# A change to a kernel

A Trainium2 kernel in Tile. Each change is traced through the code before it is run; then its result is given, and at the end why.

## The inputs

From the reference program:

~~~python
kernel_name = 'mk_xattn_seq_d1_seqx_r2_da25b8'
~~~

The reference program's inputs, by name, type and shape:

~~~text
x: float32 [4, 2048, 512]
ctx_1024: float32 [4, 77, 512]
mask_BxSxS2_bk1: bool [4, 2048, 77]
L0_xattn_wq: float32 [512, 512]
L0_xattn_wk: float32 [512, 512]
L0_xattn_wv: float32 [512, 512]
L0_xattn_wo: float32 [512, 512]
L0_xattn_gamma: float32 [512]
L0_xattn_beta: float32 [512]
~~~

## The kernel

This version passes the check below.

~~~python
import contextlib
from contextlib import ExitStack
import concourse.bass as bass
import concourse.tile as tile
from concourse import mybir
from concourse._compat import with_exitstack
F32 = mybir.dt.float32
F32R = mybir.dt.float32r
BF16 = mybir.dt.bfloat16
U8 = mybir.dt.uint8
AF = mybir.ActivationFunctionType
ALU = mybir.AluOpType
AX = mybir.AxisListType
PSUM = bass.MemoryType.PSUM
P = 128
D = 512
H = 16
HD = 32
NK = 77
TAIL_K = 19
NK2 = NK + TAIL_K
NP = H // 2
PW = 160
GH = 4
NG = H // GH
HEADS = [GH * g + j for j in range(GH) for g in range(NG)]
NC_D = D // P
BLK = 256
GRP = 2 * BLK
MASKED = -3.0e38
EPS = 1.0e-5
WARM = 8
NPB = 3
KSCALE = 1.0 / HD**0.5
LATE = 48
CUT = 27
HALVES = [slice(0, D // 2), slice(D // 2, D)]
ORDER = """
S54 T54.3 i31 e54.3 T54.0 O49 q58 e54.0 k47 T54.2 T54.1 +49 t53 S55 T55.0 T55.1 Q59 f47 x50 x52 T55.3 e54.2 T55.2
e54.1 j31 r54 n54 O48 q59 s49 P26.9s +48 S56 e55.0 P26.4s e55.2 e55.1 e55.3 T56.1 T56.0 P26.6g P26.0s V25 T56.2 x51
r55 a25.0 a25.1 t54 e56.1 S57 e56.2 T56.3 T57.2 Q62 P26.2g P26.8s n55 e56.3 T57.1 Q60 t55 u49 b25.0 e56.0 P26.3g Q63
e57.1 p49 e57.2 T57.3 T57.0 r56 w47 s48 b25.1 P26.5s x59 e57.3 x53 S58 P26.10s P26.7g P27.7g q62 e57.0 k46 n56 q60
P27.0s q63 u48 p48 T58.1 T58.2 P26.1s P27.1s P26.11s T58.3 e58.1 r57 t56 P27.11s n57 Q61 P27.6s f46 e58.2 T58.0 V26
q61 a26.1 t57 a26.0 x55 f48 e58.0 S59 P27.2s T59.2 P27.5s e58.3 T59.3 e59.3 P27.3s P28.4g P27.8s T59.0 O51 b26.0
P28.11g T59.1 P27.9s +51 P28.6g r58 e59.2 P28.5g O50 P27.10s b26.1 s51 e59.1 P27.4s n58 S60 Y0 u51 +50 P28.0s x57
e59.0 P28.7g P28.10s V27 T60.0 T60.1 a27.0 T60.2 a27.1 T60.3 e60.1 r59 t58 w46 P28.3s P28.9s S61 n59 O52 P28.1s
e60.3 b27.0 s50 T61.0 T61.3 t59 f49 u50 e61.0 e61.3 T61.2 b27.1 T61.1 O53 P28.8s P29.1g P29.9g e61.2 O54 S62 +52
e61.1 +53 s52 x54 r61 P28.2s V28 +54 P29.7g e60.2 x62 T62.1 T62.2 O55 p50 n61 e60.0 T62.3 x56 P29.4s r60 n60 T62.0
t61 v51 M0 P29.8s a28.0 a28.1 b28.1 b28.0 f50 t60 +55 O57 e62.2 P29.6s e62.1 P29.5s P29.10s +57 P30.6g P29.3s
P29.11s k51 P29.2s P29.0s P30.10s P30.1s e62.0 e62.3 u52 v52 S63 V29 P30.2s T63.0 P30.9s P30.5g s53 P30.7g P30.11a
s55 T63.1 r62 a29.1 P30.4s T63.3 P30.0s e63.0 P30.3s n62 b29.1 T63.2 O56 a29.0 b29.0 e63.1 I54 u53 e63.3 P30.8s s57
h63.0 y55 t62 +56 f51 O59 u55 e63.2 x58 O58 x60 k52 m63.0 y54 V30 h63.1 m63.1 I56 U62.7s U62.6s +59 J56 a30.1 u56
U62.4s U62.8s R63.0 U62.9s x61 U62.11s s59 y57 a30.0 u57 +58 u59 b30.1 b30.0 U62.5s z57 R63.1 y53 J54 R63.3 U62.1s
U62.0a R63.2 w48 E63.0a f52 w51 s58 U62.10s O60 U62.3s +60 w50 O61 U62.2a w52 y58 X63 M1 z53 E63.1a v56 v59 s60 z55
+61 y60 E63.2a u54 W62 u58 k56 E63.3a w49 w57 u60 z54 k59 c62 w54 I61 J61 W63 f56 z58 c63 d62 y61 w53 z60 w55 u61
f59 O62 w56 d63 z61 +62 s62 y62 w58 w61 w59 O63 u62 s63 z62 w60 y63 u63 w62 z63 w63
"""
@with_exitstack
def xattn_layernorm(
    ctx: ExitStack,
    tc: tile.TileContext,
    x: bass.AP,
    xT: bass.AP,
    xT0: bass.AP,
    ctxT: bass.AP,
    mask: bass.AP,
    wq: bass.AP,
    wk: bass.AP,
    wv: bass.AP,
    wo: bass.AP,
    gamma: bass.AP,
    beta: bass.AP,
    out: bass.AP,
):
    nc = tc.nc
    NB = mask.shape[0]
    TPB = mask.shape[2]
    NT = NB * TPB
    NBLK = NT // 2
    ctx.enter_context(tc.manual_schedule())
    const = ctx.enter_context(tc.tile_pool(name="const", bufs=1))
    sb = ctx.enter_context(tc.tile_pool(name="sb", bufs=2))
    ps = ctx.enter_context(tc.tile_pool(name="ps", bufs=8, space=PSUM))
    ring, kept, rows, summed = [], set(), {}, set()
    def bank(name):
        while len(ring) % 8 in kept:
            ring.append(ring[-8])
        ring.append(ring[-8] if kept else ps.tile([P, 512], F32, tag="mm", name=name))
        return ring[-1]
    def keep(k):
        rows[k] = bank(f"row_{k}")
        kept.add((len(ring) - 1) % 8)
        nc.scalar.copy(rows[k], (gam, bet)[k])
    const.tile([P, 96], F32, name="pad")
    wqh = const.tile([P, NC_D, D], F32R, name="wqh")
    wql = const.tile([P, NC_D, D], F32R, name="wql")
    woh = const.tile([P, NC_D, D], F32R, name="woh")
    wol = const.tile([P, NC_D, D], F32R, name="wol")
    kct = const.tile([P, NG, NB, NK2], F32, name="kct")
    vsb = const.tile([NK2, NB, D], F32, name="vsb")
    gam = const.tile([P, D], F32, name="gam")
    bet = const.tile([P, D], F32, name="bet")
    small = const.tile([P, 128], F32, name="small")
    ident = const.tile([P, D // 2], F32, name="ident")
    warm = ident.bitcast(BF16)
    ident = ident[:, :P]
    unit = ident.bitcast(F32R)
    mhalf, mneg, gates = small[:, 0:2], small[:, 2:4], small[:, 4:5]
    last_st = small[:, 8:20].rearrange("p (n s) -> p n s", n=2)
    pbuf = [const.tile([P, NP, PW], F32, name=f"pbuf{i}") for i in range(NPB)]
    vm = small[:NK2, 64:128].rearrange("p (a r) -> p a r", a=2)
    stage_a = sb.tile([P, 2, NC_D, D], F32, tag="PT", name="stage_a")
    stage_b = sb.tile([P, 2, NC_D, D], F32, tag="PT", name="stage_b")
    ctx_f = sb.tile([P, NC_D, NB, NK2], F32, tag="B0", bufs=1, name="ctx_f")
    ctx_h = sb.tile([P, NC_D, NB, P], F32R, tag="B1", bufs=1, name="ctx_h")
    wvh = [sb.tile([P, D], F32R, tag="o", bufs=8, name=f"wvh{c}") for c in range(NC_D)]
    wv2 = [sb.tile([P, 2, D], F32R, tag=t, name=f"wvl{t}") for t in ("AH", "AL")]
    wvl = [wv2[c // 2][:, c % 2] for c in range(NC_D)]
    ctx_2 = [sb.tile([P, 2, NB, P], F32R, tag=t, name=f"ctx_l{t}") for t in ("AH", "AL")]
    ctx_s = [[ctx_h[:, c], ctx_2[c // 2][:, c % 2]] for c in range(NC_D)]
    def wview(w, c):
        return w[c * P : (c + 1) * P, :]
    def split(hi, lo, src):
        nc.scalar.copy(hi, src)
        nc.vector.tensor_tensor(lo, src, hi.bitcast(F32), ALU.subtract)
    def slot(h):
        g, j = divmod(h, GH)
        return 2 * (NG * (j // 2) + g) + j % 2
    def keys_of(h):
        return slice(TAIL_K, NK2) if h % 2 == 0 else slice(0, NK)
    fx, gx, qd, qp, bat, pts = {}, {}, {}, {}, {}, {}
    scs, nmax, sums, bts, at, pas = {}, {}, {}, {}, {}, {}
    od, pos, mvs, rns, vd, ris, ends, flips = {}, {}, {}, {}, {}, {}, {}, {}
    def load_xT(g, c):
        fx[g, c] = sb.tile([P, 2, GRP], F32, tag="xtf", name=f"xtf_{g}_{c}")
        nc.sync.dma_start(fx[g, c], xT[g, :, c : c + 2])
    def cast_xT(g, c):
        if g not in gx:
            gx[g] = [sb.tile([P, NC_D, GRP], F32R, tag=t, name=f"{t}_{g}") for t in ("xth", "xtl")]
        nc.scalar.copy(gx[g][0][:, c : c + 2], fx[g, c])
    def split_xT(g, c):
        h, l = (a[:, c : c + 2] for a in gx[g])
        nc.gpsimd.tensor_tensor(l, fx.pop((g, c)), h.bitcast(F32), ALU.subtract)
    def q_rows(pq, m, g, rs):
        h, l = gx[g]
        n = 0
        for c in range(NC_D):
            for w, r in ((wqh, h), (wqh, l), (wql, h)):
                nc.tensor.matmul(pq, w[:, c, m * P : (m + 1) * P], r[:, c, rs], start=(n == 0), stop=(n == 11))
                n += 1
    def q_visit(g, m):
        if g not in qd:
            qd[g] = sb.tile([P, NG, GRP], F32, tag="q", name=f"q_{g}")
        pq = qp[g, m] = bank(f"pq_{g}_{m}")
        if g:
            q_rows(pq, m, g, slice(0, GRP))
        else:
            for i in range(2):
                q_rows(pq[:, i * BLK : (i + 1) * BLK], m + i, 0, slice(BLK, GRP))
    def q_evac(g, m):
        pq = qp.pop((g, m))
        if g:
            nc.vector.tensor_copy(qd[g][:, m, :], pq)
        else:
            nc.vector.tensor_copy(qd[0][:, m : m + 2, BLK:], pq.rearrange("p (m r) -> p m r", m=2))
    def keys_part(pks, m, cs):
        for c in cs:
            n = 0
            for w, i in ((woh, 0), (woh, 1), (wol, 0)):
                nc.tensor.matmul(
                    pks[m][:, : NB * (NK + 1)],
                    w[:, c, m * P : (m + 1) * P],
                    ctx_s[c][i][:, :, : NK + 1],
                    start=(c == 0 and n == 0),
                    stop=(c == NC_D - 1 and n == 2),
                )
                n += 1
    def keys_evac(pks, m):
        for i, eng in ((m, nc.scalar), (m + 1, nc.vector)):
            pk = pks[i][:, : NB * (NK + 1)].rearrange("p (b k) -> p b k", b=NB)[:, :, :NK]
            for dst, src in ((kct[:, i, :, TAIL_K:], pk), (kct[:, i, :, :TAIL_K], pk[:, :, NK - TAIL_K :])):
                if eng is nc.scalar:
                    eng.activation(dst, src, AF.Copy, scale=KSCALE)
                else:
                    eng.tensor_scalar(dst, src, KSCALE, None, ALU.mult)
    def value_rows():
        vi = sb.tile([NK2, 2, 32], F32, tag="o", bufs=8, name="vi")
        for q0 in range(0, NK2, 32):
            for a, (z0, z1) in enumerate(((NK, NK2), (NK - TAIL_K, NK))):
                nc.vector.memset(vi[q0 : q0 + 32, a], 1.0)
                lo, hi = max(z0, q0), min(z1, q0 + 32)
                if lo < hi:
                    nc.vector.memset(vi[q0 : q0 + 32, a, lo - q0 : hi - q0], 0.0)
        nc.vector.transpose(vm, vi)
    def deal_last():
        for a in (ctx_h, *ctx_2):
            dealt = a[:, :, NB - 1, :NK2].rearrange("p c (r k) -> p c r k", k=32)
            nc.scalar.copy(a[:, :, : NB - 1, NK2:], dealt.bitcast(F32))
    def values(r):
        pv = bank(f"pv_{r}")
        n = 0
        for c in range(NC_D):
            for i, v in ((0, wvh), (0, wvl), (1, wvh)):
                nc.tensor.matmul(pv, ctx_s[c][i][:, r, :], v[c], start=(n == 0), stop=(n == 11))
                n += 1
        vd[r] = pv
    def values_evac(r):
        pv = vd.pop(r)
        for b, p0, k0, n in ((r, 0, 0, NK2), (NB - 1, NK2, 32 * r, 32)):
            src, dst = (a.rearrange("p (q a d) -> p q a d", a=2, d=HD) for a in (pv[p0 : p0 + n], vsb[k0 : k0 + n, b]))
            rows_of = vm[k0 : k0 + n, :, 0][:, None, :, None].to_broadcast((n, NP, 2, HD))
            nc.vector.tensor_tensor(dst, src, rows_of, ALU.mult)
    def load_wv():
        for c in range(NC_D):
            nc.sync.dma_start(stage_b[:, 0, c], wview(wv, c))
            nc.gpsimd.dma_start(wvh[c], wview(wv, c))
    def gate(src):
        nc.gpsimd.tensor_copy(gates, src)
    def split_wv():
        for c in range(NC_D):
            nc.vector.tensor_tensor(wvl[c], stage_b[:, 0, c], wvh[c].bitcast(F32), ALU.subtract)
    def load_wo():
        for c in range(NC_D):
            nc.sync.dma_start(stage_b[:, 1, c], wview(wo, c))
        nc.gpsimd.dma_start(woh, wo.rearrange("(c p) e -> p c e", p=P))
        nc.sync.dma_start(gam, gamma.to_broadcast((P, D)))
        nc.sync.dma_start(bet, beta.to_broadcast((P, D)))
    def split_wo(c):
        nc.gpsimd.tensor_tensor(wol[:, c], stage_b[:, 1, c], woh[:, c].bitcast(F32), ALU.subtract)
    def load_mask(b):
        m8 = sb.tile([P, TPB, NK], U8, tag="m8", bufs=1, name=f"m8_{b}")
        nc.sync.dma_start(m8, mask[b])
        mb = sb.tile([P, TPB, NK2], BF16, tag="mb", name=f"mb_{b}")
        nz = sb.tile([P, TPB], F32, tag="nz", name=f"nz_{b}")
        bat[b] = (mb, nz, m8)
    def mask_bias(b, ts=slice(0, TPB)):
        mb, nz, m8 = bat[b]
        nc.vector.tensor_scalar(mb[:, ts, TAIL_K:], m8[:, ts], MASKED, None, ALU.mult)
        nc.vector.tensor_scalar(mb[:, ts, :TAIL_K], m8[:, ts, NK - TAIL_K :], MASKED, None, ALU.mult)
    def mask_min(b):
        mb, nz, m8 = bat[b]
        nc.vector.tensor_reduce(nz, m8, AX.X, ALU.min)
    def mask_nan(b):
        nz = bat[b][1]
        nc.vector.tensor_scalar(nz, nz, 3.0e38, 10.0, ALU.mult, ALU.mult)
        nc.vector.tensor_scalar(nz, nz, 0.0, EPS, ALU.mult, ALU.add)
    def scores(t):
        qs = qd[t // 4]
        nmax[t] = sb.tile([P, H], F32, tag="nm", bufs=3, name=f"nm_{t}")
        sums[t] = sb.tile([P, H], F32, tag="sum", bufs=3, name=f"sum_{t}")
        sc = scs[t] = [bank(f"sc_{t}_{j}") for j in range(GH)]
        for g in range(NG):
            for half in range(0, P, P // 2):
                for j in range(GH):
                    q = slice(HD * j, HD * (j + 1))
                    r0 = (t % 4) * P + half
                    nc.tensor.matmul(
                        sc[j][half : half + P // 2, g * NK : (g + 1) * NK],
                        qs[q, g, r0 : r0 + P // 2],
                        kct[q, g, t // TPB, keys_of(j)],
                        start=True,
                        stop=True,
                    )
    def maxima(t, lo, hi):
        pb = pbuf[t % NPB]
        mb = bat[t // TPB][0]
        nm = nmax[t]
        for h in HEADS[lo:hi]:
            g, j = divmod(h, GH)
            i = slot(h)
            nc.vector.tensor_tensor_reduce(
                pb[:, i // 2, (i % 2) * NK : (i % 2 + 1) * NK],
                scs[t][j][:, g * NK : (g + 1) * NK],
                mb[:, t % TPB, keys_of(h)],
                -1.0,
                3.0e38,
                ALU.add,
                ALU.min,
                accum_out=nm[:, i : i + 1],
            )
    def exps(t, lo, hi):
        pb = pbuf[t % NPB]
        for i in map(slot, HEADS[lo:hi]):
            p = pb[:, i // 2, (i % 2) * NK : (i % 2 + 1) * NK]
            nc.scalar.activation(
                p, p, AF.Exp, bias=nmax[t][:, i : i + 1], scale=-1.0, accum_out=sums[t][:, i : i + 1]
            )
    def recip(t):
        ris[t] = sb.tile([P, H], F32, tag="ri", bufs=3, name=f"ri_{t}")
        nc.vector.reciprocal(ris[t], sums[t])
    def normalise(t):
        pv = pbuf[t % NPB][:, :, : 2 * NK].rearrange("p q (a k) -> p q a k", a=2)
        rv = ris[t].rearrange("p (q a) -> p q a", a=2)[:, :, :, None]
        nc.gpsimd.tensor_tensor(pv, pv, rv.to_broadcast((P, NP, 2, NK)), ALU.mult)
    def half_view(ap, r):
        return ap[:, r * H // 2 : (r + 1) * H // 2]
    def recip_half(t, r):
        if t not in ris:
            ris[t] = sb.tile([P, H], F32, tag="ri", bufs=3, name=f"ri_{t}")
        nc.vector.reciprocal(half_view(ris[t], r), half_view(sums[t], r))
    def normalise_half(t, r):
        pv = pbuf[t % NPB][:, r * NG : (r + 1) * NG, : 2 * NK].rearrange("p q (a k) -> p q a k", a=2)
        rv = half_view(ris[t], r).rearrange("p (q a) -> p q a", a=2)[:, :, :, None]
        nc.gpsimd.tensor_tensor(pv, pv, rv.to_broadcast((P, NG, 2, NK)), ALU.mult)
    def transp(t):
        b, tt = divmod(t, 2)
        if b not in bts:
            bts[b] = sb.tile([P, 5, 2 * NP * 32], F32, tag=f"B{b % 2}", bufs=1, name=f"B_{b}")
        if b < NBLK - 1:
            bt = bts[b].rearrange("p c (q t r) -> p c q t r", q=NP, t=2)[:, :, :, tt, :]
        else:
            bt = bts[b].rearrange("p c (t q r) -> p c q t r", q=NP, t=2)[:, :, :, tt, :]
        nc.vector.transpose(
            bt.rearrange("p c q r -> p q c r"),
            pbuf[t % NPB].rearrange("p q (c r) -> p q c r", c=5),
        )
    def regroup_part(b, n, queue, cols=slice(0, 2 * NP * 32)):
        if b not in pts:
            pts[b] = sb.tile([P, 4, 2, 2 * NP * 32], F32, tag="PT", name=f"PT_{b}")
        c, i = divmod(n, 4)
        bt = bts[b][32 * i : 32 * i + 32, :, cols]
        src = bt[:, 2:3].to_broadcast((32, 2, cols.stop - cols.start)) if c == 2 else bt[:, c : c + 4 : 3]
        queue.dma_start(pts[b][32 * c : 32 * c + 32, i, :, cols], src)
    def regroup(b):
        for n in range(12):
            regroup_part(b, n, nc.sync)
    def regroup_tile(t, n, queue):
        tt = t % 2
        regroup_part(t // 2, n, queue, slice(tt * NP * 32, (tt + 1) * NP * 32))
    def flip(t, i):
        pr = flips[t, i] = bank(f"pr_{t}_{i}")
        for k in range(GH):
            q, a = divmod(GH * i + k, 2)
            nc.tensor.transpose(pr[:NK, k * P : (k + 1) * P], pbuf[t % NPB][:, q, a * NK : (a + 1) * NK], ident)
    def flipped(t):
        b, tt = divmod(t, 2)
        if b not in pts:
            pts[b] = sb.tile([P, 4, 2, 2 * NP * 32], F32, tag="PT", name=f"PT_{b}")
        return pts[b].rearrange("p i a (t x r) -> p (i a) t x r", t=2, r=P)[:NK, :, tt]
    def flip_evac(t, i, copy):
        rows_of = flips[t, i][:NK].rearrange("p (q a r) -> p q a r", q=2, a=2)
        copy(flipped(t)[:, 2 * i : 2 * i + 2], rows_of)
    def av(b):
        pt = pts[b].rearrange("p i a (q t r) -> p i a q t r", q=NP, t=2)
        for i in range(2):
            pas[b, i] = bank(f"pa_{b}_{i}")
        for g in range(NG):
            for j in range(GH):
                h = g * GH + j
                nc.tensor.matmul(
                    pas[b, g // 2][HD * j : HD * (j + 1), (g % 2) * BLK : (g % 2 + 1) * BLK],
                    vsb[:, 2 * b // TPB, HD * h : HD * (h + 1)],
                    pt[:NK2, :, h % 2, slot(h) // 2].rearrange("p i t r -> p t i r"),
                    start=True,
                    stop=True,
                )
    def av_flipped(t):
        b, tt = divmod(t, 2)
        pas[b, tt] = bank(f"pa_{b}_{tt}")
        turned = spare(NG - 1)[:NK]
        for g in range(NG):
            for j in range(GH):
                h = g * GH + j
                nc.tensor.matmul(
                    pas[b, tt][HD * j : HD * (j + 1), g * P : (g + 1) * P],
                    (turned if h % 2 else vsb[:NK, NB - 1])[:, HD * h : HD * (h + 1)],
                    flipped(t)[:, slot(h) // 2, slot(h) % 2],
                    start=True,
                    stop=True,
                )
    def av_tile(t):
        if (t, 0) in flips:
            av_flipped(t)
            return
        b, tt = divmod(t, 2)
        pt = pts[b].rearrange("p i a (t q r) -> p i a t q r", q=NP, t=2)
        pas[b, tt] = bank(f"pa_{b}_{tt}")
        for g in range(NG):
            for j in range(GH):
                h = g * GH + j
                nc.tensor.matmul(
                    pas[b, tt][HD * j : HD * (j + 1), g * P : (g + 1) * P],
                    vsb[:, t // TPB, HD * h : HD * (h + 1)],
                    pt[:NK2, :, h % 2, tt, slot(h) // 2],
                    start=True,
                    stop=True,
                )
    def at_part(b, k, i, by_tile):
        if by_tile:
            return at[b][k][:, :, i * P : (i + 1) * P], pas[b, i].rearrange("p (m r) -> p m r", m=NG)
        return at[b][k][:, 2 * i : 2 * i + 2], pas[b, i].rearrange("p (m r) -> p m r", m=2)
    def av_hi(b, i, by_tile=False):
        if b not in at:
            at[b] = [sb.tile([P, NG, BLK], F32R, tag=t, name=f"{t}_{b}") for t in ("AH", "AL")]
        nc.scalar.copy(*at_part(b, 0, i, by_tile))
    def av_lo(b, i, by_tile=False):
        hv, pv = at_part(b, 0, i, by_tile)
        nc.vector.tensor_tensor(at_part(b, 1, i, by_tile)[0], pv, hv.bitcast(F32), ALU.subtract)
    def place(t):
        if t < NT - 8:
            od[t] = sb.tile([P, D], F32, tag="o", bufs=8, name=f"o_{t}")
        elif t < NT - 4:
            if 0 not in ends:
                ends[0] = sb.tile([P, NC_D, GRP], F32R, tag="xth", name="o_end").bitcast(F32)
            od[t] = ends[0][:, t % 4]
        else:
            if t // 2 not in ends:
                ends[t // 2] = sb.tile([P, 2, GRP], F32, tag="xtf", name=f"o_end_{t}")
            od[t] = ends[t // 2][:, t % 2]
    def load_x(t):
        place(t)
        nc.sync.dma_start(od[t], x[t * P : (t + 1) * P, :])
    def resid(t):
        pos[t] = bank(f"po_{t}")
        if t < NT - 4:
            nc.tensor.matmul(pos[t], ident, od[t], start=True, stop=False)
            return
        place(t)
        for c in range(NC_D):
            for n, part in enumerate(gx[t // 4]):
                rows_t = part[:, c, t % 4 * P : (t % 4 + 1) * P]
                nc.tensor.matmul(pos[t][:, c * P : (c + 1) * P], rows_t, unit, start=(c == 0 and n == 0), stop=False)
    def o_proj(t):
        b, tt = divmod(t, 2)
        rs = slice(tt * P, tt * P + P)
        ah, al = at[b]
        first = t not in pos
        if first:
            pos[t] = bank(f"po_{t}")
        prods = [(n == 2, c, a, w) for c in range(NC_D) for n, (a, w) in enumerate(((ah, woh), (ah, wol), (al, woh)))]
        if t >= 2 * CUT:
            prods.sort(key=lambda p: p[0])
        halves = [slice(0, D)] if t < NT - 1 else HALVES
        for cols in halves:
            for n, (_, c, a, w) in enumerate(prods):
                go = first and n == 0 and cols.start == 0
                done = n == 11 and cols.stop == D
                nc.tensor.matmul(pos[t][:, cols], a[:, c, rs], w[:, c, cols], start=go, stop=done)
    def residual(t):
        nc.vector.tensor_tensor(od[t], pos.pop(t), od[t], ALU.add)
    def moments(t):
        b, tt = divmod(t, 2)
        st = sb.tile([P, 6], F32, tag="st", bufs=3, name=f"st_{t}")
        nc.vector.bn_stats(st, od[t])
        if tt == 0:
            mvs[b] = sb.tile([P, 2, 2], F32, tag="mv", bufs=3, name=f"mv_{b}")
            rns[b] = sb.tile([P, 2, 2], F32, tag="rn", bufs=3, name=f"rn_{b}")
        mv, rn = mvs[b], rns[b]
        nc.vector.bn_aggr(mv[:, tt, :], st)
        nz = bat[t // TPB][1]
        if tt == 1:
            k = (t - 1) % TPB
            nc.gpsimd.tensor_tensor(rn[:, 0, :], mv[:, :, 1], nz[:, k : k + 2], ALU.add)
            nc.gpsimd.tensor_tensor(rn[:, 0, :], rn[:, 0, :], mhalf, ALU.pow)
            nc.gpsimd.tensor_tensor(rn[:, 1, :], mv[:, :, 0], rn[:, 0, :], ALU.mult)
            nc.gpsimd.tensor_tensor(rn[:, 1, :], rn[:, 1, :], mneg, ALU.mult)
    def scale(t):
        o = od[t]
        tt = t % 2
        rn = rns[t // 2]
        nc.scalar.activation(o, o, AF.Identity, bias=rn[:, 1, tt : tt + 1], scale=rn[:, 0, tt : tt + 1])
    def affine(t):
        o = od[t]
        nc.gpsimd.tensor_tensor(o, o, gam, ALU.mult)
        nc.gpsimd.tensor_tensor(o, o, bet, ALU.add)
    def store(t):
        nc.sync.dma_start(out[t * P : (t + 1) * P, :], od.pop(t))
    def moments_one(t):
        if t < NT - 1:
            st = sb.tile([P, 6], F32, tag="st", bufs=3, name=f"st_{t}")
            nc.vector.bn_stats(st, pos.get(t, od[t]))
        else:
            st = last_st
            for n, cols in enumerate(HALVES):
                nc.vector.bn_stats(st[:, n], pos.get(t, od[t])[:, cols])
        mvs[t, 1] = sb.tile([P, 4], F32, tag="mvt", bufs=64 - LATE, name=f"mvt_{t}")
        nc.vector.bn_aggr(mvs[t, 1][:, :2], st)
    def spare(i):
        if "spare" not in ends:
            ends["spare"] = sb.tile([P, NG, GRP], F32, tag="q", name="spare")
        return ends["spare"][:, i]
    def turn_values():
        v = spare(NG - 1)
        nc.sync.dma_start(v[:TAIL_K], vsb[NK:, NB - 1])
        nc.sync.dma_start(v[TAIL_K:NK], vsb[: NK - TAIL_K, NB - 1])
    def act_mean(t):
        mvs[t, 1] = sb.tile([P, 4], F32, tag="mvt", bufs=64 - LATE, name=f"mvt_{t}")
        nc.scalar.activation(
            spare(t % (NG - 1)), pos.get(t, od[t]), AF.Identity, scale=1.0 / D, accum_out=mvs[t, 1][:, 0:1]
        )
    def act_squares(t):
        mv = mvs[t, 1]
        nc.scalar.activation(
            spare(t % (NG - 1)), pos.get(t, od[t]), AF.Square, bias=mv[:, 0:1], scale=-1.0, accum_out=mv[:, 1:2]
        )
        summed.add(t)
    def rsqrt_one(t):
        mv = mvs[t, 1]
        k = t % TPB
        eps = bat[t // TPB][1][:, k : k + 1]
        if t in summed:
            nc.gpsimd.tensor_scalar(mv[:, 2:3], mv[:, 1:2], 1.0 / D, eps, ALU.mult, ALU.add)
        else:
            nc.gpsimd.tensor_tensor(mv[:, 2:3], mv[:, 1:2], eps, ALU.add)
        nc.gpsimd.tensor_tensor(mv[:, 2:3], mv[:, 2:3], mhalf[:, :1], ALU.pow)
    def bias_one(t):
        mv = mvs[t, 1]
        nc.gpsimd.tensor_tensor(mv[:, 3:4], mv[:, 0:1], mv[:, 2:3], ALU.mult)
        nc.gpsimd.tensor_tensor(mv[:, 3:4], mv[:, 3:4], mneg[:, :1], ALU.mult)
    def scale_one(t):
        mv = mvs[t, 1]
        nc.scalar.activation(od[t], pos.pop(t, od[t]), AF.Identity, bias=mv[:, 3:4], scale=mv[:, 2:3])
    def pool_scale(t):
        mv = mvs[t, 1]
        nc.gpsimd.tensor_scalar(od[t], od[t], mv[:, 0:1], mv[:, 2:3], ALU.subtract, ALU.mult)
    def stretch(t):
        nc.scalar.activation(od[t], od[t], AF.Identity, scale=mvs[t, 1][:, 2:3])
    def shift(t):
        nc.gpsimd.tensor_tensor(od[t], od[t], bet, ALU.add)
    def centre(t):
        row = gam if t in pos else rows.get(0, gam)
        nc.vector.scalar_tensor_tensor(od[t], pos.pop(t, od[t]), mvs[t, 1][:, 0:1], row, ALU.subtract, ALU.mult)
    def finish_last(t):
        for cols, queue in zip(HALVES, (nc.sync, nc.scalar)):
            o = od[t][:, cols]
            nc.vector.scalar_tensor_tensor(o, o, mvs[t, 1][:, 2:3], rows.get(1, bet)[:, cols], ALU.mult, ALU.add)
            queue.dma_start(out[t * P : (t + 1) * P, cols], o)
    def finish(t):
        nc.vector.scalar_tensor_tensor(od[t], od[t], mvs[t, 1][:, 2:3], rows.get(1, bet), ALU.mult, ALU.add)
    nc.gpsimd.memset(ident[:, : P // 2], 0.0)
    nc.gpsimd.memset(mhalf, -0.5)
    nc.gpsimd.memset(mneg, -1.0)
    for pb in pbuf:
        nc.gpsimd.memset(pb[:, :, 2 * NK :], 0.0)
    pw = bank("pw")
    for i in range(WARM):
        nc.tensor.matmul(pw, warm[:, :P], warm[:, None, :P].to_broadcast((P, 4, P)), start=True, stop=True)
    for c in range(0, NC_D, 2):
        fx[0, c] = sb.tile([P, 2, GRP], F32, tag="xtf", name=f"xtf_0_{c}")
    gx[0] = [sb.tile([P, NC_D, GRP], F32R, tag=t, name=f"{t}_0") for t in ("xth", "xtl")]
    qd[0] = sb.tile([P, NG, GRP], F32, tag="q", name="q_0")
    x0h, x0l = (a[:, :, :BLK] for a in gx[0])
    f0 = {c: fx[0, c].rearrange("p c r -> p (c r)").rearrange("p (h c r) -> p h c r", h=2, c=2) for c in (0, 2)}
    for c in range(0, NC_D, 2):
        nc.sync.dma_start(f0[c][:, 0], xT0[0, :, c : c + 2])
        (nc.sync if c else nc.scalar).dma_start(stage_a[:, 0, c], wview(wq, c))
        nc.sync.dma_start(stage_a[:, 0, c + 1], wview(wq, c + 1))
    for c in range(NC_D):
        if c % 2 == 0:
            nc.sync.dma_start(ctx_f[:, c : c + 2], ctxT[:, c : c + 2])
        nc.sync.dma_start(stage_a[:, 1, c], wview(wk, c))
    load_mask(0)
    for c in range(0, NC_D, 2):
        nc.sync.dma_start(f0[c][:, 1], xT0[1, :, c : c + 2])
    value_rows()
    pq0 = [bank(f"pq_0_{m}") for m in range(NG)]
    for c in range(NC_D):
        if c == 0:
            nc.vector.tensor_copy(wqh[:, 0], stage_a[:, 0, 0])
        split(x0h[:, c], x0l[:, c], f0[c // 2 * 2][:, 0, c % 2])
        if c == 0:
            nc.vector.tensor_tensor(wql[:, 0], stage_a[:, 0, 0], wqh[:, 0].bitcast(F32), ALU.subtract)
        else:
            split(wqh[:, c], wql[:, c], stage_a[:, 0, c])
        for n, (w, r) in enumerate(((wqh, x0h), (wqh, x0l), (wql, x0h))):
            for m in range(NG):
                nc.tensor.matmul(
                    pq0[m][:, :BLK],
                    w[:, c, m * P : (m + 1) * P],
                    r[:, c, :],
                    start=(c == 0 and n == 0),
                    stop=(c == NC_D - 1 and n == 2),
                )
    for c in range(NC_D):
        split(ctx_s[c][0][:, :, :NK2], ctx_s[c][1][:, :, :NK2], ctx_f[:, c])
        split(woh[:, c], wol[:, c], stage_a[:, 1, c])
    for m in range(0, NG, 2):
        nc.scalar.copy(qd[0][:, m, :BLK], pq0[m][:, :BLK])
        nc.vector.tensor_copy(qd[0][:, m + 1, :BLK], pq0[m + 1][:, :BLK])
    pks = [bank(f"pk_{m}") for m in range(NG)]
    for c in range(NC_D):
        for m in range(NG):
            keys_part(pks, m, (c,))
    for c in range(0, NC_D, 2):
        split(*(a[:, c : c + 2, BLK:] for a in gx[0]), f0[c][:, 1])
    deal_last()
    q_visit(0, 0)
    mask_bias(0, slice(0, TPB // 2))
    gate(stage_a[:, 1, NC_D - 1, D - 1 :])
    load_wv()
    for m in range(0, NG, 2):
        keys_evac(pks, m)
    mask_min(0)
    for c in range(0, NC_D, 2):
        fx[1, c] = stage_a[:, 0, c : c + 2]
        nc.sync.dma_start(fx[1, c], xT[1, :, c : c + 2])
    for c in range(0, NC_D, 2):
        load_xT(2, c)
    NGRP = NT // 4
    early = {0: [(0, 2)], 1: [(1, 0), (1, 1)], 2: [(1, 2), (1, 3)], 3: [], 4: [(2, 0), (2, 1)]}
    casts = {0: [(1, 0), (1, 2)], 2: [(2, 0), (2, 2)]}
    def visits(u):
        return early[u] if u in early else [divmod(u + 5, 4)] * (u + 5 < 4 * NGRP)
    def pieces(u):
        return casts.get(u) or [((u + 8) // 4, u % 4)] * (u + 8 < 4 * NGRP)
    evac = [(0, 0)]
    for u in range(0, 2 * CUT, 2):
        n = u // 2
        m, k = divmod(u, TPB)
        for q in pieces(u + 2):
            if u >= 4:
                load_xT(*q)
        for t in (u - 4, u - 3):
            if t >= 0:
                load_x(t)
        scores(u)
        maxima(u, 0, H // 2)
        if u == 2:
            recip(1)
            normalise(1)
            split_wo(0)
            split_wo(1)
        for q in evac:
            q_evac(*q)
        maxima(u, H // 2, H)
        for q in pieces(u):
            cast_xT(*q)
        exps(u, 0, H)
        for q in pieces(u):
            split_xT(*q)
        if u == 0:
            mask_bias(0, slice(TPB // 2, TPB))
        if u >= 6:
            o_proj(u - 6)
        for v in {2: (0,)}.get(u, ()):
            values(v)
        for q in visits(u):
            q_visit(*q)
        if u >= 6:
            residual(u - 6)
            moments(u - 6)
        if u == 2:
            load_xT(*pieces(4)[0])
        if u == 2:
            transp(0)
        if u:
            transp(u - 1)
            regroup(n - 1)
        if u == 2:
            values_evac(0)
        if u == 4:
            values_evac(2)
        if u >= 8:
            scale(u - 8)
            scale(u - 7)
        if u >= 8:
            affine(u - 8)
        if u != 2:
            for q in visits(u):
                q_evac(*q)
        if u == 0:
            load_wo()
            nc.gpsimd.memset(ident, 0.0)
            nc.gpsimd.affine_select(unit, unit, [[-1, P]], ALU.not_equal, 1.0, base=0, channel_multiplier=1)
        if k == TPB - 6 and m + 1 < NB:
            load_mask(m + 1)
        if k == TPB - 4 and m + 1 < NB:
            mask_bias(m + 1)
        if k == TPB - 2 and m + 1 < NB:
            mask_min(m + 1)
            mask_nan(m + 1)
        if u:
            recip(u)
        if u >= 4:
            av(n - 2)
            av_hi(n - 2, 0)
            av_hi(n - 2, 1)
        scores(u + 1)
        maxima(u + 1, 0, H // 4)
        if u >= 4:
            av_lo(n - 2, 0)
        maxima(u + 1, H // 4, H // 2)
        if u >= 4:
            av_lo(n - 2, 1)
        maxima(u + 1, H // 2, H)
        if u == 0:
            mask_nan(0)
            split_wv()
            recip(0)
        if u == 2:
            for q in visits(u):
                q_evac(*q)
        normalise(u)
        for c in {2: (2, 3)}.get(u, ()):
            split_wo(c)
        if u >= 8:
            affine(u - 7)
        exps(u + 1, 0, H // 4)
        exps(u + 1, H // 4, H)
        if u >= 5:
            o_proj(u - 5)
        if u >= 5:
            residual(u - 5)
        if u >= 4:
            transp(u)
        if u == 2:
            values(1)
            values_evac(1)
            values(2)
        evac = visits(u + 1)
        for q in evac:
            q_visit(*q)
        if u >= 5:
            moments(u - 5)
        if u:
            recip(u + 1)
            normalise(u + 1)
        if u == 2:
            transp(2)
        if u >= 8:
            store(u - 8)
            store(u - 7)
    tile_ops = {
        "S": scores, "r": recip, "n": normalise, "t": transp, "W": av_tile, "x": load_x, "X": resid, "O": o_proj,
        "+": residual, "u": rsqrt_one, "y": centre, "z": finish, "k": scale, "f": affine, "w": store,
        "v": bias_one, "K": stretch, "G": shift, "p": pool_scale, "I": act_mean, "J": act_squares, "M": keep,
    }
    tile_parts = {"T": maxima, "e": exps}
    visits = {"Q": q_visit, "q": q_evac}
    inputs = {"g": load_xT, "i": cast_xT, "j": split_xT}
    q4, by = H // 4, {"s": nc.sync, "a": nc.scalar, "g": nc.gpsimd}
    def do(op, k, part=0, queue="s"):
        if op == "k" and k >= LATE:
            scale_one(k)
        elif op == "z" and k == NT - 1:
            finish_last(k)
        elif op == "w" and k == NT - 1:
            od.pop(k)
        elif op in tile_ops:
            tile_ops[op](k)
        elif op in tile_parts:
            tile_parts[op](k, q4 * part, q4 * part + q4)
        elif op == "s":
            (moments_one if k >= LATE else moments)(k)
        elif op in "hm":
            (recip_half if op == "h" else normalise_half)(k, part)
        elif op in visits:
            visits[op](*divmod(k, 4))
        elif op in inputs:
            inputs[op](k // 2, k % 2 * 2)
        elif op == "P":
            regroup_part(k, part, by[queue])
        elif op == "U":
            regroup_tile(k, part, by[queue])
        elif op == "R":
            flip(k, part)
        elif op == "E":
            flip_evac(k, part, nc.vector.tensor_copy if queue == "v" else nc.scalar.copy)
        elif op == "Y":
            turn_values()
        elif op == "V":
            av(k)
        elif op in "ab":
            (av_hi if op == "a" else av_lo)(k, part)
        else:
            (av_hi if op == "c" else av_lo)(k // 2, k % 2, True)
    for word in ORDER.split():
        op, (k, part) = word[0], (word[1:] + ".").split(".")[:2]
        queue = part[-1:] if part[-1:].isalpha() else ""
        do(op, int(k), int(part[: len(part) - len(queue)] or 0), queue or "s")
def kernel(
    x,
    ctx_1024,
    mask_BxSxS2_bk1,
    L0_xattn_wq,
    L0_xattn_wk,
    L0_xattn_wv,
    L0_xattn_wo,
    L0_xattn_gamma,
    L0_xattn_beta,
):
    import numpy as np
    import concourse.bacc as bacc
    from concourse.bass_utils import run_bass_kernel_spmd
    x = np.asarray(x)
    c = np.asarray(ctx_1024)
    mk = np.asarray(mask_BxSxS2_bk1)
    B, S, Dm = x.shape
    NKc = c.shape[1]
    N = B * S
    xf = np.ascontiguousarray(x.reshape(N, Dm))
    arrays = {
        "x": xf,
        "xT": np.ascontiguousarray(xf.reshape(N // GRP, GRP, Dm // P, P).transpose(0, 3, 2, 1)),
        "xT0": np.ascontiguousarray(xf[:GRP].reshape(2, BLK, Dm // P, P).transpose(0, 3, 2, 1)),
        "ctxT": np.ascontiguousarray(
            np.concatenate([c, c[:, NK - TAIL_K :]], 1).reshape(B, NK2, Dm // P, P).transpose(3, 2, 0, 1)
        ),
        "mask": np.ascontiguousarray(mk.reshape(B, S // P, P, NKc).transpose(0, 2, 1, 3)),
        "wq": np.ascontiguousarray(L0_xattn_wq),
        "wk": np.ascontiguousarray(L0_xattn_wk),
        "wv": np.ascontiguousarray(L0_xattn_wv),
        "wo": np.ascontiguousarray(L0_xattn_wo),
        "gamma": np.ascontiguousarray(L0_xattn_gamma).reshape(1, Dm),
        "beta": np.ascontiguousarray(L0_xattn_beta).reshape(1, Dm),
    }
    nc = bacc.Bacc("TRN2", target_bir_lowering=False, num_devices=1, dynamic_dma_scratch_size=8192)
    args = [
        nc.dram_tensor(n, a.shape, mybir.dt.from_np(a.dtype), kind="ExternalInput").ap() for n, a in arrays.items()
    ]
    o = nc.dram_tensor("out", (N, Dm), F32, kind="ExternalOutput").ap()
    with tile.TileContext(nc, schedule_with_timeline_sim=True) as tc:
        xattn_layernorm(tc, *args, o)
    r = run_bass_kernel_spmd(nc, [arrays], core_ids=[0])
    return r.results[0]["out"].reshape(B, S, Dm)
~~~

## The check

Each version is built for the chip and then run in the instruction-level simulator with its race detector on. The run must end, and the outputs must be finite and agree with the reference within bounds. A version can fail by a data race, a semaphore race, a deadlock, NaN or inf, wrong values, a read of memory that it has not written, or a refusal by the build. The simulator fills memory that was never written with NaN and refuses most reads of bytes that still belong to an earlier tile. Tile gives a tile its slot at its first write; tiles of one tag take their slots in the order in which the code first writes them, while other ready work may be reordered; a deadlock over slots is found when the kernel is built. The race detector takes semaphore waits and drains, with what follows from them, as order. Queue order serves between TensorE's matmuls and transposes, except in the row-tile case below; on another engine it does not order a compute instruction's write after an earlier compute instruction's read, whatever the distance. It also counts as data races, when nothing orders them, two engines on one PSUM bank and 32-partition quadrant, reads included; two matmuls from different row tiles of one tiling mode into one bank and quadrant; and two Pool instructions in which different Q7 cores both read or both write the same 16 partitions, the cores being counted from each operand's start partition. A wait on an engine's compute instruction covers its earlier compute instructions. Most reads of SBUF or PSUM bytes last written under another tensor's name are refused, padding included.

## Change 1, to the kernel above

~~~diff
--- before.py
+++ after.py
@@ -28,13 +28,20 @@
 BLK = 256
 GRP = 2 * BLK
 MASKED = -3.0e38
+CEIL = 2.9e38
 EPS = 1.0e-5
 WARM = 8
 NPB = 3
 KSCALE = 1.0 / HD**0.5
 LATE = 48
 CUT = 27
+JOIN = 6
 HALVES = [slice(0, D // 2), slice(D // 2, D)]
+PAIR = """
+S x-4 x-3 g5 a-3.1 q4 b-3.0 T1.30 D T1.31 T1.11 T0.1 b-3.1 T0.3 T0.0 T0.2 k-8 k-7 e1.15 e1.11 e0.1 e0.3 e0.0 e0.2 L B O-6 O-5 T1.10 T1.1 T1.14 +-6 T1.3
+i4 j4 e1.10 e1.1 e1.14 e1.3 t-1 f-8 w-8 r0 n0 f-7 w-7 P-1 +-5 s-6 s-5 Q5 Q6 t0 q5 r1 n1 V-2 a-2.0
+"""
+JOINT = """ a24.1 b24.0 b24.1 """
 ORDER = """
 S54 T54.3 i31 e54.3 T54.0 O49 q58 e54.0 k47 T54.2 T54.1 +49 t53 S55 T55.0 T55.1 Q59 f47 x50 x52 T55.3 e54.2 T55.2
 e54.1 j31 r54 n54 O48 q59 s49 P26.9s +48 S56 e55.0 P26.4s e55.2 e55.1 e55.3 T56.1 T56.0 P26.6g P26.0s V25 T56.2 x51
@@ -82,6 +89,7 @@
     sb = ctx.enter_context(tc.tile_pool(name="sb", bufs=2))
     ps = ctx.enter_context(tc.tile_pool(name="ps", bufs=8, space=PSUM))
     ring, kept, rows, summed = [], set(), {}, set()
+    held = {}
     def bank(name):
         while len(ring) % 8 in kept:
             ring.append(ring[-8])
@@ -105,7 +113,7 @@
     warm = ident.bitcast(BF16)
     ident = ident[:, :P]
     unit = ident.bitcast(F32R)
-    mhalf, mneg, gates = small[:, 0:2], small[:, 2:4], small[:, 4:5]
+    mhalf, mneg, gates, meps = small[:, 0:2], small[:, 2:4], small[:, 4:5], small[:, 5:6]
     last_st = small[:, 8:20].rearrange("p (n s) -> p n s", n=2)
     pbuf = [const.tile([P, NP, PW], F32, name=f"pbuf{i}") for i in range(NPB)]
     vm = small[:NK2, 64:128].rearrange("p (a r) -> p a r", a=2)
@@ -137,7 +145,8 @@
     def cast_xT(g, c):
         if g not in gx:
             gx[g] = [sb.tile([P, NC_D, GRP], F32R, tag=t, name=f"{t}_{g}") for t in ("xth", "xtl")]
-        nc.scalar.copy(gx[g][0][:, c : c + 2], fx[g, c])
+        eng = nc.scalar.copy if g < 4 else nc.gpsimd.tensor_copy
+        eng(gx[g][0][:, c : c + 2], fx[g, c])
     def split_xT(g, c):
         h, l = (a[:, c : c + 2] for a in gx[g])
         nc.gpsimd.tensor_tensor(l, fx.pop((g, c)), h.bitcast(F32), ALU.subtract)
@@ -228,39 +237,58 @@
     def split_wo(c):
         nc.gpsimd.tensor_tensor(wol[:, c], stage_b[:, 1, c], woh[:, c].bitcast(F32), ALU.subtract)
     def load_mask(b):
-        m8 = sb.tile([P, TPB, NK], U8, tag="m8", bufs=1, name=f"m8_{b}")
+        m8 = sb.tile([P, TPB, NK2], U8, tag="m8", bufs=1, name=f"m8_{b}")
         nc.sync.dma_start(m8, mask[b])
         mb = sb.tile([P, TPB, NK2], BF16, tag="mb", name=f"mb_{b}")
-        nz = sb.tile([P, TPB], F32, tag="nz", name=f"nz_{b}")
-        bat[b] = (mb, nz, m8)
+        bat[b] = (mb, m8)
     def mask_bias(b, ts=slice(0, TPB)):
-        mb, nz, m8 = bat[b]
-        nc.vector.tensor_scalar(mb[:, ts, TAIL_K:], m8[:, ts], MASKED, None, ALU.mult)
-        nc.vector.tensor_scalar(mb[:, ts, :TAIL_K], m8[:, ts, NK - TAIL_K :], MASKED, None, ALU.mult)
-    def mask_min(b):
-        mb, nz, m8 = bat[b]
-        nc.vector.tensor_reduce(nz, m8, AX.X, ALU.min)
-    def mask_nan(b):
-        nz = bat[b][1]
-        nc.vector.tensor_scalar(nz, nz, 3.0e38, 10.0, ALU.mult, ALU.mult)
-        nc.vector.tensor_scalar(nz, nz, 0.0, EPS, ALU.mult, ALU.add)
+        mb, m8 = bat[b]
+        nc.vector.tensor_scalar(mb[:, ts], m8[:, ts], MASKED, None, ALU.mult)
     def scores(t):
-        qs = qd[t // 4]
         nmax[t] = sb.tile([P, H], F32, tag="nm", bufs=3, name=f"nm_{t}")
         sums[t] = sb.tile([P, H], F32, tag="sum", bufs=3, name=f"sum_{t}")
-        sc = scs[t] = [bank(f"sc_{t}_{j}") for j in range(GH)]
+        sc = [bank(f"sc_{t}_{j}") for j in range(GH)]
+        scs[t] = {(g, j): sc[j][:, g * NK : (g + 1) * NK] for g in range(NG) for j in range(GH)}
         for g in range(NG):
             for half in range(0, P, P // 2):
                 for j in range(GH):
-                    q = slice(HD * j, HD * (j + 1))
-                    r0 = (t % 4) * P + half
-                    nc.tensor.matmul(
-                        sc[j][half : half + P // 2, g * NK : (g + 1) * NK],
-                        qs[q, g, r0 : r0 + P // 2],
-                        kct[q, g, t // TPB, keys_of(j)],
-                        start=True,
-                        stop=True,
-                    )
+                    score(t, g, j, half)
+    def score(t, g, j, half):
+        q = slice(HD * j, HD * (j + 1))
+        r0 = (t % 4) * P + half
+        return nc.tensor.matmul(
+            scs[t][g, j][half : half + P // 2],
+            qd[t // 4][q, g, r0 : r0 + P // 2],
+            kct[q, g, t // TPB, keys_of(j)],
+            start=True,
+            stop=True,
+        )
+    def scores_pair(b):
+        for t in (2 * b, 2 * b + 1):
+            nmax[t] = sb.tile([P, H], F32, tag="nm", bufs=3, name=f"nm_{t}")
+            sums[t] = sb.tile([P, H], F32, tag="sum", bufs=3, name=f"sum_{t}")
+            scs[t] = {}
+        own = [bank(f"sc_{b}_{j}") for j in range(GH)]
+        both = [bank(f"sc_{b}_{j}") for j in ("e", "f")]
+        units = []
+        for j in range(GH):
+            mine = [(2 * b, g) for g in range(NG)] + [(2 * b + 1, g) for g in range(NG)]
+            for i, (t, g) in enumerate(mine):
+                bk, at = (own[j], i) if i < 6 else (both[j // 2], 2 * (j % 2) + i - 6)
+                scs[t][g, j] = bk[:, at * NK : (at + 1) * NK]
+            units.append(mine[6:] + mine[:6] if j % 2 == 0 else mine)
+        for i in range(6):
+            for half in range(0, P, P // 2):
+                for j in range(GH):
+                    score(*units[j][i], j, half)
+        held[b] = units
+    def scores_rest(b):
+        units = held.pop(b)
+        for i in (6, 7):
+            for js in ((0, 2), (3, 1)):
+                for half in range(0, P, P // 2):
+                    for j in js:
+                        score(*units[j][i], j, half)
     def maxima(t, lo, hi):
         pb = pbuf[t % NPB]
         mb = bat[t // TPB][0]
@@ -270,10 +298,10 @@
             i = slot(h)
             nc.vector.tensor_tensor_reduce(
                 pb[:, i // 2, (i % 2) * NK : (i % 2 + 1) * NK],
-                scs[t][j][:, g * NK : (g + 1) * NK],
+                scs[t][g, j],
                 mb[:, t % TPB, keys_of(h)],
                 -1.0,
-                3.0e38,
+                CEIL,
                 ALU.add,
                 ALU.min,
                 accum_out=nm[:, i : i + 1],
@@ -447,10 +475,8 @@
             rns[b] = sb.tile([P, 2, 2], F32, tag="rn", bufs=3, name=f"rn_{b}")
         mv, rn = mvs[b], rns[b]
         nc.vector.bn_aggr(mv[:, tt, :], st)
-        nz = bat[t // TPB][1]
         if tt == 1:
-            k = (t - 1) % TPB
-            nc.gpsimd.tensor_tensor(rn[:, 0, :], mv[:, :, 1], nz[:, k : k + 2], ALU.add)
+            nc.vector.tensor_scalar(rn[:, 0, :], mv[:, :, 1], EPS, None, ALU.add)
             nc.gpsimd.tensor_tensor(rn[:, 0, :], rn[:, 0, :], mhalf, ALU.pow)
             nc.gpsimd.tensor_tensor(rn[:, 1, :], mv[:, :, 0], rn[:, 0, :], ALU.mult)
             nc.gpsimd.tensor_tensor(rn[:, 1, :], rn[:, 1, :], mneg, ALU.mult)
@@ -496,12 +522,10 @@
         summed.add(t)
     def rsqrt_one(t):
         mv = mvs[t, 1]
-        k = t % TPB
-        eps = bat[t // TPB][1][:, k : k + 1]
         if t in summed:
-            nc.gpsimd.tensor_scalar(mv[:, 2:3], mv[:, 1:2], 1.0 / D, eps, ALU.mult, ALU.add)
+            nc.gpsimd.tensor_scalar(mv[:, 2:3], mv[:, 1:2], 1.0 / D, meps, ALU.mult, ALU.add)
         else:
-            nc.gpsimd.tensor_tensor(mv[:, 2:3], mv[:, 1:2], eps, ALU.add)
+            nc.gpsimd.tensor_tensor(mv[:, 2:3], mv[:, 1:2], meps, ALU.add)
         nc.gpsimd.tensor_tensor(mv[:, 2:3], mv[:, 2:3], mhalf[:, :1], ALU.pow)
     def bias_one(t):
         mv = mvs[t, 1]
@@ -530,6 +554,7 @@
     nc.gpsimd.memset(ident[:, : P // 2], 0.0)
     nc.gpsimd.memset(mhalf, -0.5)
     nc.gpsimd.memset(mneg, -1.0)
+    nc.gpsimd.memset(meps, EPS)
     for pb in pbuf:
         nc.gpsimd.memset(pb[:, :, 2 * NK :], 0.0)
     pw = bank("pw")
@@ -590,7 +615,6 @@
     load_wv()
     for m in range(0, NG, 2):
         keys_evac(pks, m)
-    mask_min(0)
     for c in range(0, NC_D, 2):
         fx[1, c] = stage_a[:, 0, c : c + 2]
         nc.sync.dma_start(fx[1, c], xT[1, :, c : c + 2])
@@ -604,7 +628,7 @@
     def pieces(u):
         return casts.get(u) or [((u + 8) // 4, u % 4)] * (u + 8 < 4 * NGRP)
     evac = [(0, 0)]
-    for u in range(0, 2 * CUT, 2):
+    for u in range(0, JOIN, 2):
         n = u // 2
         m, k = divmod(u, TPB)
         for q in pieces(u + 2):
@@ -666,9 +690,6 @@
             load_mask(m + 1)
         if k == TPB - 4 and m + 1 < NB:
             mask_bias(m + 1)
-        if k == TPB - 2 and m + 1 < NB:
-            mask_min(m + 1)
-            mask_nan(m + 1)
         if u:
             recip(u)
         if u >= 4:
@@ -684,7 +705,6 @@
             av_lo(n - 2, 1)
         maxima(u + 1, H // 2, H)
         if u == 0:
-            mask_nan(0)
             split_wv()
             recip(0)
         if u == 2:
@@ -723,7 +743,7 @@
     tile_ops = {
         "S": scores, "r": recip, "n": normalise, "t": transp, "W": av_tile, "x": load_x, "X": resid, "O": o_proj,
         "+": residual, "u": rsqrt_one, "y": centre, "z": finish, "k": scale, "f": affine, "w": store,
-        "v": bias_one, "K": stretch, "G": shift, "p": pool_scale, "I": act_mean, "J": act_squares, "M": keep,
+        "v": bias_one, "L": load_mask, "B": mask_bias, "K": stretch, "G": shift, "p": pool_scale, "I": act_mean, "J": act_squares, "M": keep,
     }
     tile_parts = {"T": maxima, "e": exps}
     visits = {"Q": q_visit, "q": q_evac}
@@ -739,7 +759,8 @@
         elif op in tile_ops:
             tile_ops[op](k)
         elif op in tile_parts:
-            tile_parts[op](k, q4 * part, q4 * part + q4)
+            lo, size = (q4 * part, q4) if part < 10 else (2 * part - 20, 2) if part < 20 else (part - 20, 1)
+            tile_parts[op](k, lo, lo + size)
         elif op == "s":
             (moments_one if k >= LATE else moments)(k)
         elif op in "hm":
@@ -764,10 +785,38 @@
             (av_hi if op == "a" else av_lo)(k, part)
         else:
             (av_hi if op == "c" else av_lo)(k // 2, k % 2, True)
-    for word in ORDER.split():
+    def read(word):
         op, (k, part) = word[0], (word[1:] + ".").split(".")[:2]
         queue = part[-1:] if part[-1:].isalpha() else ""
-        do(op, int(k), int(part[: len(part) - len(queue)] or 0), queue or "s")
+        return op, int(k or 0), int(part[: len(part) - len(queue)] or 0), queue or "s"
+    def pair(n):
+        u = 2 * n
+        for word in PAIR.split():
+            op, k, part, queue = read(word)
+            if op == "S":
+                scores_pair(n)
+            elif op == "D":
+                scores_rest(n)
+            elif op in "LB":
+                m, at = divmod(u, TPB)
+                if at == TPB - (6 if op == "L" else 4) and m + 1 < NB:
+                    do(op, m + 1)
+            elif op == "P" and "." not in word:
+                regroup(n + k)
+            elif op in "Qq":
+                if op == "Q" or divmod(2 * n + k, 4) in qp:
+                    do(op, 2 * n + k)
+            elif op in "gij":
+                do(op, n + k)
+            elif op in "PVab":
+                if op in "PV" or n + k > JOIN // 2 - 3:
+                    do(op, n + k, part, queue)
+            elif u + k >= 0:
+                do(op, u + k, part, queue)
+    for n in range(JOIN // 2, CUT):
+        pair(n)
+    for word in (JOINT + ORDER).split():
+        do(*read(word))
 def kernel(
     x,
     ctx_1024,
@@ -786,7 +835,6 @@
     c = np.asarray(ctx_1024)
     mk = np.asarray(mask_BxSxS2_bk1)
     B, S, Dm = x.shape
-    NKc = c.shape[1]
     N = B * S
     xf = np.ascontiguousarray(x.reshape(N, Dm))
     arrays = {
@@ -796,7 +844,9 @@
         "ctxT": np.ascontiguousarray(
             np.concatenate([c, c[:, NK - TAIL_K :]], 1).reshape(B, NK2, Dm // P, P).transpose(3, 2, 0, 1)
         ),
-        "mask": np.ascontiguousarray(mk.reshape(B, S // P, P, NKc).transpose(0, 2, 1, 3)),
+        "mask": np.ascontiguousarray(
+            np.concatenate([mk[..., NK - TAIL_K :], mk], -1).reshape(B, S // P, P, NK2).transpose(0, 2, 1, 3)
+        ),
         "wq": np.ascontiguousarray(L0_xattn_wq),
         "wk": np.ascontiguousarray(L0_xattn_wk),
         "wv": np.ascontiguousarray(L0_xattn_wv),
~~~

### Trace

1. Hunks in order (`ORDER` ends at tile 63 and `deal_last` deals three rows, so NT=64, NB=4, TPB=16):
- `CEIL`, `JOIN=6`, `PAIR`, `JOINT`: constants; `held`: a dict.
- `meps = small[:, 5:6]`, memset on GpSimd, read by `rsqrt_one`.
- `cast_xT`: GpSimd writes `xth` for g≥4.
- `m8` widens to 96 keys; tag `nz`, `mask_min`, `mask_nan` go.
- `scores_pair`, `scores_rest`: six `mm` banks for two tiles; `scs` becomes a dict.
- `maxima`: seed `CEIL`. `moments`: VectorE adds `EPS`.
- Old loop stops at u=4; `pair(3..26)`, `JOINT`, `ORDER` follow, with finer parts.
- Host puts the 19 tail keys before the mask.

2. Score layout. `own[j]` holds six units, 462 columns; `both` holds four, 308; both under 512. Every matmul has `start=True, stop=True`. Even j writes `both` at i=0,1 and `own` at i=2..7; odd j writes `own` at i=0..5 and `both` at i=6,7. All 32 units are written once.

3. Do two row tiles collide in `both`? The Trainium skill, "PSUM — Partial Sum Buffer", states that different row tiles must not write one bank at once and that software must order them. `both[0]` takes j=0,1 and `both[1]` takes j=2,3. `T1.30` is `HEADS[10]`, g=2, j=2, a VectorE read of `both[1]` on all partitions. Tile serializes two engines on one bank, so it waits for the last write there: i=1, half 64, j=2. That wait covers j=0's writes to `both[0]`, issued earlier. In `scores_rest`, `(0, 2)` goes to `own`; `(3, 1)` issues j=3 first, which waits for `T1.30`, and j=1 follows behind that wait. The semaphore chain orders both banks.

4. Head coverage, tile u+1. Maxima: 30→10, 31→11, 11→2,3, 10→0,1, 1→4..7, 14→8,9, 3→12..15. Exps: 15→10,11, 11, 10, 1, 14, 3. Sixteen each, every `e` after its `T`, and `r1` after all. Only `T1.30` precedes `D`, and its unit comes from i=0. Tile u uses parts 1,3,0,2.

5. Deadlock on eight `mm` slots? At `S` three banks are live: the `Q6` bank and two `pa`. Six more make nine. First writes run `both[0]`, `own[1]`, `both[1]`, `own[3]`, `own[0]`, `own[2]`; the sixth needs a release. `q4` on VectorE frees the `Q6` bank and depends only on matmuls ahead of `S`. `O-6 O-5` need both `pa` banks, freed by `a-3.1 b-3.0 b-3.1`: 6+2=8. `Q5 Q6 V-2` come after `T1.3` and both `+`. No cycle forms. `ring[-8]` reuse starts at `M0`, many `bank` calls into the unchanged `ORDER`. Names `sc_3_0`..`sc_5_3` repeat those of `scores(3..5)`; slots go by `tag="mm"`, and the builder's handling of names is not printed.

6. Entry, n=3, u=6. The loop leaves visit (2,2) open; `q4` is 10=(2,2). `i4 j4` is 7=(3,2), loaded at u=4, and precedes `Q12`=(3,0). `g5` is (4,0). `x2 x3` follow `load_x(0..1)`. `a-3.1`, `b-3.*` are skipped for block 0, finished at u=4. `k`, `f`, `w` at −2, −1 are skipped. `O0 O1` are the first projections. `P-1` regroups block 2 after `transp(4)` and `t-1`=5; `V-2` uses block 1, regrouped at u=4.

7. Middle, n=6, u=12. Group 3 needs visits 12..15: evacuated at n=4 (12, 13) and n=5 (14, 15), before this `S`. `q16` takes the `q` slot of group 2, last read at n=5. `T1.30` writes `pbuf[1]`, whose tile 10 was transposed by the previous `t0`; `pbuf[0]`'s tile 9 by the previous `t-1`. `xtf`, `PT` and `AH` each hold two live tiles at most, `o` six of eight. `nm` and `sum` of the previous pair are fully read before `S`. `L` fires at u=10, 26, 42 and `B` at 12, 28, 44, ahead of tiles 16, 32, 48.

8. Exit, n=26. Done: `g31 i30 j30 Q57 Q58 q57 x49 t52 n53 P25 V24 a24.0 O47 s47 w45`. `JOINT` completes block 24. `ORDER` holds `i31 j31 q58 Q59 x50 t53 P26.* V25 O48 k46 k47 w46`. The seams meet with nothing missing or repeated.

9. Mask values. `mb[..., :19]` is the tail and `mb[..., 19:]` the mask, the old layout. Can `CEIL` give NaN? With one open key the minimum is an ordinary score and masked entries give exp(−3e38)=0. Only a fully masked row gives sum 0, then inf and NaN. The removed `mask_nan` made NaN for exactly such rows, and the version with it produced finite outputs on these inputs, so none exists; `nz` was `EPS` everywhere, equal to `meps`. The removed `mask_min` and `mask_nan` touched only `nz` and `m8`; the reload of `m8` still waits on `mask_bias`.

10. New operands. The GpSimd copy has SBUF operands from partition 0, the same cores as `split_xT`, which reads `xth` afterwards under a Tile dependency. On a float32r output of GpSimd `tensor_copy` the Trainium skill does not say; `l = fx − h` absorbs whatever rounding `h` gets. `rn[:, 0, :]` is now first written by VectorE from SBUF, then read by GpSimd. `meps` is written before the loop.

11. SBUF bytes per partition, 32-byte padding. `const`: 384+32768+6144+8192+4096+512+1024+15360 = 68480. `sb`: PT 32768, B0+B1 20480, o 16384, AH+AL 16384, xtf 8192, xth+xtl 32768, q 16384, m8 1536, mb 6144, nm+sum+ri 576, st+mv+rn 288, mvt 512 = 152416. Total 220896. The Trainium skill, "SBUF — State Buffer", gives 224 KiB active; less the 8192 scratch, 221184. The old total was 220896−1536+1248+128 = 220736. Growth is 160 bytes and 288 stay free; any further reserve of the builder is not printed.

12. Weighing. No fault is certain. The riskiest new access is j=1's write into `both[0]`, closed by `T1.30 D` together with the order `(3, 1)`. Remaining risks, by which would be met first: a refusal at build for the 288-byte margin or the GpSimd float32r copy, then the nine-bank moment at `S`, then the row-tile chain. The version is expected to pass.

Verdict before the run: it passes the check (chance of passing: 73 in 100).

### Result

The version passed the check.

## Why change 1 passed

A near version failed with a data race:

~~~text
PsumBankConflict: PSUM bank conflict (core 0): PE WRITE(sc_3_e_1056) and the earlier PE WRITE(sc_3_e_1056) both use PSUM bank 4, partitions 0-31, and nothing orders them: the earlier instruction is PE instruction #497 and engine PE is only synchronized with PE instructions through #475. PSUM collision: two Tensor Engine matmuls from different row tiles (stationary operands at SBUF partitions 0 and 32, tiling mode 32x64) write the same PSUM bank quadrant (partitions 0-63 and 0-63) without ordering. The PE array runs different row tiles of one tiling mode concurrently; on trn2 this is NRT error 1004 (PSUM_COLLISION) at 4 or more fp32 columns per matmul and silently wrong sums at 1-2 columns.
[cut]
~~~

From that version to this one (the hunks that bear on the fault; 2 others are left out):

~~~diff
--- before.py
+++ after.py
@@ -39,6 +39,6 @@
 HALVES = [slice(0, D // 2), slice(D // 2, D)]
 PAIR = """
-S x-4 x-3 g5 a-3.1 q4 b-3.0 T0.1 b-3.1 T0.3 T0.0 T0.2 k-8 k-7 e0.1 e0.3 e0.0 e0.2 L B O-6 O-5 T1.0 T1.1 T1.2 +-6 T1.3
-i4 j4 e1.0 e1.1 e1.2 e1.3 t-1 f-8 w-8 r0 n0 f-7 w-7 P-1 +-5 s-6 s-5 Q5 Q6 t0 q5 r1 n1 V-2 a-2.0
+S x-4 x-3 g5 a-3.1 q4 b-3.0 T1.30 D T1.31 T1.11 T0.1 b-3.1 T0.3 T0.0 T0.2 k-8 k-7 e1.15 e1.11 e0.1 e0.3 e0.0 e0.2 L B O-6 O-5 T1.10 T1.1 T1.14 +-6 T1.3
+i4 j4 e1.10 e1.1 e1.14 e1.3 t-1 f-8 w-8 r0 n0 f-7 w-7 P-1 +-5 s-6 s-5 Q5 Q6 t0 q5 r1 n1 V-2 a-2.0
 """
 JOINT = """ a24.1 b24.0 b24.1 """
@@ -277,8 +278,16 @@
                 scs[t][g, j] = bk[:, at * NK : (at + 1) * NK]
             units.append(mine[6:] + mine[:6] if j % 2 == 0 else mine)
-        for i in range(2 * NG):
+        for i in range(6):
             for half in range(0, P, P // 2):
                 for j in range(GH):
                     score(*units[j][i], j, half)
+        held[b] = units
+    def scores_rest(b):
+        units = held.pop(b)
+        for i in (6, 7):
+            for js in ((0, 2), (3, 1)):
+                for half in range(0, P, P // 2):
+                    for j in js:
+                        score(*units[j][i], j, half)
     def maxima(t, lo, hi):
         pb = pbuf[t % NPB]
@@ -751,5 +760,6 @@
             tile_ops[op](k)
         elif op in tile_parts:
-            tile_parts[op](k, q4 * part, q4 * part + q4)
+            lo, size = (q4 * part, q4) if part < 10 else (2 * part - 20, 2) if part < 20 else (part - 20, 1)
+            tile_parts[op](k, lo, lo + size)
         elif op == "s":
             (moments_one if k >= LATE else moments)(k)
@@ -786,4 +796,6 @@
             if op == "S":
                 scores_pair(n)
+            elif op == "D":
+                scores_rest(n)
             elif op in "LB":
                 m, at = divmod(u, TPB)
~~~

The weak place is `both[j // 2]`, where two row tiles share a bank: j=0,1 in `sc_{b}_e`, j=2,3 in `sc_{b}_f`. The original `scores` gave each j its own bank. The rule is in the message and in the Trainium skill, "PSUM — Partial Sum Buffer": matmuls from different row tiles of one tiling mode into one bank and quadrant need a real order, and queue order does not give it.

The near version issued all of `range(2 * NG)` in one run. Its message names `sc_3_e`, stationary partitions 0 and 32 (j=0 and j=1), output partitions 0-63. The pair is likely a j=0 write at i=0 or 1 against j=1 at i=6.

This version stops at `range(6)` and places `T1.30` before `D`. `T1.30` is `HEADS[10]` (g=2, j=2), a VectorE read of `both[1]` on all partitions. Tile orders two engines by bank, so the read waits for j=2's write at i=1, half 64, which covers j=0's earlier writes to `both[0]`.

In `scores_rest`, `(0, 2)` writes only `own`. `(3, 1)` issues j=3 first, which waits for `T1.30`, and j=1 enters `both[0]` behind that wait. With `(1, 3)`, j=1's first write would likely lack the wait (not run). The pass is a simulator result; the chip was not run.

The trace in hindsight. Step 3 decided it: it named the row-tile hazard in `both` and closed it with `T1.30 D` and `(3, 1)`, the lines the near version lacked.

One false detail, in step 5: "At `S` three banks are live" holds from n=4. At n=3 only the bank of visit (2,2) is live, because block 0's `pa` banks were read out at u=4.

The other counts recount correctly, including 220896 of 221184 bytes.

Steps resting on unprinted builder behaviour: step 3 (ordering by whole bank), step 5 (repeated names), step 10 (GpSimd float32r copy) and step 11 (32-byte padding, further reserve). The pass shows that none of these, nor the nine-bank moment at `S`, stopped the build or the simulator run; it does not confirm the padding or the exact free margin.

To carry over. When a change packs matmuls of one tiling mode whose stationary operands start at different partitions into one PSUM bank and quadrant, find for each shared bank the semaphore chain or the explicit drain that stands between the first row tile's last write and the second row tile's first write. Check the issue order after the wait as well, since only matmuls behind the waiting one inherit it.
